# A change to a kernel

A Trainium2 kernel in Tile for eight cores. Each change is traced through the code before it is run; then its result is given, and at the end why.

## The inputs

From the reference program:

~~~python
kernel_name = 'mk_vit_tower_cls_d1_tok_img1024_r4_31c033'
~~~

The reference program's inputs, by name, type and shape, before any split over the cores:

~~~text
x: bfloat16 [64, 3, 96, 96]
cls_tok: bfloat16 [1, 1, 256]
L0_tok_W: bfloat16 [256, 768]
L0_tok_b: bfloat16 [256]
L0_tok_pos_embd: bfloat16 [1, 36, 256]
L0_attn_Wq: bfloat16 [256, 256]
L0_attn_Wk: bfloat16 [256, 256]
L0_attn_Wv: bfloat16 [256, 256]
L0_attn_Wo: bfloat16 [256, 256]
L0_ffn_gate_w: bfloat16 [16, 256]
L0_ffn_gate_bias: bfloat16 [16]
L0_ffn_w1: bfloat16 [16, 128, 256]
L0_ffn_w2: bfloat16 [16, 256, 128]
L0_ffn_w3: bfloat16 [16, 128, 256]
L0_ffn_ws1: bfloat16 [128, 256]
L0_ffn_ws2: bfloat16 [256, 128]
L0_ffn_ws3: bfloat16 [128, 256]
~~~

## The kernel

This version passes the check below.

~~~python
from contextlib import ExitStack
from concourse import bass, mybir
from concourse.replica_groups import get_cc_xor_peer_info
BF = mybir.dt.bfloat16
F32 = mybir.dt.float32
ALU = mybir.AluOpType
ACTF = mybir.ActivationFunctionType
AX = mybir.AxisListType
ET = mybir.EngineType
TILES = [(0, 3), (3, 3), (6, 2)]
ROWS = [(0, 40), (40, 128), (168, 128)]
BIG = 1.0e30
def input_shard_spec():
    e = ("core_a", "core_b", "hbm")
    return {
        "x": (e, None, None, None),
        "L0_ffn_w1": (e, None, None),
        "L0_ffn_w2": (e, None, None),
        "L0_ffn_w3": (e, None, None),
    }
def kernel(tc, ins, outs):
    nc = tc.nc
    ins = {k: v[tuple(slice(None) for _ in v.shape)] for k, v in ins.items()}
    out = outs[0][:, :, :]
    x = ins["x"]
    PE, V, S, G = nc.tensor, nc.vector, nc.scalar, nc.gpsimd
    with ExitStack() as ctx:
        const = ctx.enter_context(tc.tile_pool(name="const", bufs=1))
        work = ctx.enter_context(tc.tile_pool(name="work", bufs=2))
        small = ctx.enter_context(tc.tile_pool(name="small", bufs=6))
        hpool = ctx.enter_context(tc.tile_pool(name="hp", bufs=17))
        dpool = ctx.enter_context(tc.tile_pool(name="dram", bufs=1, space=bass.MemoryType.DRAM))
        psh = ctx.enter_context(tc.psum_pool(name="psh", bufs=1))
        psb = ctx.enter_context(tc.psum_pool(name="psb", bufs=1))
        turns, order = [0], [0, 1, 2, 3, 4]
        def ps(shape, dt=F32, bank=None):
            if bank is None:
                bank = order[turns[0] % 5]
                turns[0] += 1
            return psb.tile(shape, dt, name=f"b{bank}", tag=f"b{bank}")
        def f32(t):
            names = "abcde"[:len(t.shape) - 1]
            return t.rearrange(f"p {' '.join(names)} -> p ({' '.join(names)})").bitcast(F32)
        xs = const.tile([96, 3, 768], BF, name="xs")
        xv = x.rearrange("b c h w -> (b c h w)").rearrange("(j p f) -> p j f", j=3, p=96)
        for j in range(3):
            nc.sync.dma_start(out=xs[:, j, :], in_=xv[:, j, :])
        W_sb = const.tile([128, 2, 768], BF, name="W_sb")
        Wt_ = ins["L0_tok_W"].rearrange("(a p) d -> p a d", p=128)
        for k0 in (0, 384):
            nc.sync.dma_start(out=W_sb[:, :, k0:k0 + 384], in_=Wt_[:, :, k0:k0 + 384])
        w13 = const.tile([128, 2, 2, 256], BF, name="w13")
        w2n = const.tile([128, 2, 2, 128], BF, name="w2n")
        nc.sync.dma_start(out=w13[:, 0], in_=ins["L0_ffn_w1"].rearrange("e i d -> i e d"))
        nc.sync.dma_start(out=w13[:, 1], in_=ins["L0_ffn_w3"].rearrange("e i d -> i e d"))
        nc.sync.dma_start(out=w2n[:], in_=ins["L0_ffn_w2"].rearrange("e (a p) i -> p e a i", p=128))
        wz = const.tile([128, 256], BF, name="wz")
        V.memset(wz[:], 0.0)
        zt = const.tile([128, 1], F32, name="zt")
        V.memset(zt[:], 0.0)
        posb = const.tile([128, 256], BF, name="posb")
        V.memset(posb[:], 0.0)
        nc.sync.dma_start(out=posb[0:1, :], in_=ins["cls_tok"][0])
        nc.sync.dma_start(out=posb[1:37, :], in_=ins["L0_tok_pos_embd"][0])
        nc.sync.dma_start(out=posb[37:38, :], in_=ins["L0_tok_b"].unsqueeze(0))
        Wq = const.tile([128, 2, 256], BF, name="Wq")
        Wk = const.tile([128, 2, 256], BF, name="Wk")
        Wv = const.tile([128, 2, 256], BF, name="Wv")
        Wo = const.tile([128, 2, 256], BF, name="Wo")
        for t, n in ((Wk, "Wk"), (Wq, "Wq"), (Wv, "Wv"), (Wo, "Wo")):
            nc.sync.dma_start(out=t[:], in_=ins["L0_attn_" + n].rearrange("(a p) d -> p a d", p=128))
        gw = const.tile([16, 256], BF, name="gw")
        nc.sync.dma_start(out=gw[:], in_=ins["L0_ffn_gate_w"])
        gbias = const.tile([128, 16], BF, name="gbias")
        nc.sync.dma_start(out=gbias[:], in_=ins["L0_ffn_gate_bias"].partition_broadcast(128))
        ws13 = const.tile([128, 2, 256], BF, name="ws13")
        ws2 = const.tile([128, 2, 128], BF, name="ws2")
        nc.sync.dma_start(out=ws13[:, 0], in_=ins["L0_ffn_ws1"])
        nc.sync.dma_start(out=ws13[:, 1], in_=ins["L0_ffn_ws3"])
        nc.sync.dma_start(out=ws2[:], in_=ins["L0_ffn_ws2"].rearrange("(a p) i -> p a i", p=128))
        ident = const.tile([128, 128], BF, name="ident")
        G.memset(f32(ident[:]), 0.0)
        G.affine_select(out=ident[:], in_=ident[:], compare_op=ALU.not_equal, fill=1.0,
                        base=0, pattern=[[-1, 128]], channel_multiplier=1)
        nident = const.tile([128, 128], BF, name="nident")
        G.memset(f32(nident[:]), 0.0)
        G.affine_select(out=nident[:], in_=nident[:], compare_op=ALU.not_equal, fill=-1.0,
                        base=0, pattern=[[-1, 128]], channel_multiplier=1)
        sel_t = const.tile([128, 296], BF, name="sel")
        G.memset(sel_t[:].bitcast(F32), 0.0)
        sel = sel_t[:].rearrange("p (b n) -> p b n", n=37)
        G.affine_select(out=sel, in_=sel, compare_op=ALU.not_equal, fill=1.0,
                        base=-37, pattern=[[0, 8], [0, 37]], channel_multiplier=1)
        G.memset(sel[:, :, 0:1], 0.0)
        for r in (0, 64):
            G.affine_select(out=sel, in_=sel, compare_op=ALU.not_equal, fill=1.0,
                            base=-r, pattern=[[0, 8], [-1, 37]], channel_multiplier=1)
        patchT = const.tile([128, 6, 8, 37], BF, name="patchT")
        G.memset(patchT[:, :, :, 0:1], 0.0)
        mhalf = const.tile([128, 1], F32, name="mhalf")
        G.memset(mhalf[:], -0.5)
        hm = const.tile([128, 8], F32, name="hm")
        G.memset(hm[:], 1.0)
        G.affine_select(out=hm[:], in_=hm[:], compare_op=ALU.is_ge, fill=0.0,
                        base=0, pattern=[[-16, 8]], channel_multiplier=1)
        G.affine_select(out=hm[:], in_=hm[:], compare_op=ALU.is_ge, fill=0.0,
                        base=15, pattern=[[16, 8]], channel_multiplier=-1)
        hm4 = const.tile([128, 4], F32, name="hm4")
        G.tensor_tensor(out=hm4[:], in0=hm[:, 0:4], in1=hm[:, 4:8], op=ALU.add)
        cmask = const.tile([128, 37], BF, name="cmask")
        G.memset(cmask[:], 0.0)
        for r in (0, 64):
            G.affine_select(out=cmask[r:r + 64], in_=cmask[r:r + 64], compare_op=ALU.is_ge, fill=-BIG,
                            base=0, pattern=[[-1, 37]], channel_multiplier=1)
        pexp = []
        for T in range(3):
            t = const.tile([111, 18, 37], BF, name=f"pexp{T}")
            G.memset(t[:, 16:18, :], 0.0)
            pexp.append(t)
        qz = const.tile([128, 2, 8 * 148], BF, name="qz")
        V.memset(qz[:], 0.0)
        ptz = [const.tile([111, 6, 462], BF, name=f"ptz{T}") for T in range(3)]
        for T in range(2):
            S.copy(out=ptz[T][:, :, :350].bitcast(F32), in_=zt[:111].unsqueeze(2).broadcast_to([111, 6, 175]))
        vexp_t = const.tile([111, 8 * 306], BF, name="vexp")
        vexp = vexp_t[:].rearrange("p (b r g d) -> p b r g d", b=8, r=3, g=6)
        vsb = const.tile([128, 3, 3, 6, 17], BF, name="vsb")
        vdram = dpool.tile([296, 3, 6, 17], BF, name="vdram")
        gb05 = const.tile([128, 16], F32, name="gb05")
        mv2 = const.tile([128, 2, 2], F32, name="mv2")
        rs2 = const.tile([128, 2], F32, name="rs2")
        gs8 = const.tile([128, 3, 8], F32, name="gs8")
        ob = const.tile([128, 3, 256], BF, name="ob")
        oall = const.tile([128, 3, 7, 256], BF, name="oall")
        G.memset(ptz[2][:, :, :240].bitcast(F32), 0.0)
        G.memset(vexp_t[:].bitcast(F32), 0.0)
        G.memset(vsb[:, :, :, 5, 0:16], 0.0)
        G.memset(vsb[:, :, :, :, 16], 1.0)
        G.memset(gs8[:], -BIG)
        def filler(n, rhs, K, bank=None):
            if n:
                fill = ps([128, 256], F32, bank)
                for _ in range(n):
                    PE.matmul(fill[:], lhsT=wz[:K, 0:128], rhs=rhs, start=True, stop=True, skip_group_check=True)
        filler(10, wz[:], 128)
        xsv = xs[:].rearrange("p j (ph wp pw) -> p j wp ph pw", ph=8, wp=6)
        xg = const.tile([96, 3, 6, 8, 16], BF, name="xg")
        for j in range(3):
            V.tensor_copy(out=xg[:, j], in_=xsv[:, j])
        pT4 = patchT[:].rearrange("p (c u) b n -> p c u b n", u=2)
        pTf = patchT[:].rearrange("p k b n -> p k (b n)")
        sel_f = sel_t[:]
        WT = const.tile([128, 6, 2, 128], BF, name="WT")
        WTf = WT[:].rearrange("p k a e -> p k (a e)")
        gT = const.tile([128, 2, 16], BF, name="gT")
        wmine = const.tile([128, 2, 6, 128], BF, name="wmine")
        h_ps = []
        with tc.manual_schedule(engines={ET.PE, ET.Activation, ET.DVE}):
            px = [ps([128, 8, 3, 6, 2], BF, wp) if wp < 5 else psh.tile([128, 8, 3, 6, 2], BF, name="x5", tag="h2")
                  for wp in range(6)]
            for j in range(3):
                for wp in range(6):
                    pf = px[wp][:].rearrange("p b c h u -> p (b c h u)")
                    PE.transpose(pf[:, j * 96:(j + 1) * 96],
                                 xg[:, j, wp].rearrange("p a b -> p (a b)"), ident[0:96, 0:96])
            for wp in range(6):
                for u in range(2):
                    dst = pT4[:, :, u, :, 1 + wp:37:6]
                    src = px[wp][:, :, :, :, u].rearrange("p b c h -> p c b h")
                    (V.tensor_copy if wp in (0, 2) else S.copy)(out=dst, in_=src)
            for k0 in (0, 3):
                p = psh.tile([128, 3, 2, 128], BF, name=f"w{k0}", tag=f"h{k0 // 3}")
                for k in range(3):
                    for a in range(2):
                        PE.transpose(p[:, k, a, :], W_sb[:, a, (k0 + k) * 128:(k0 + k + 1) * 128], ident[:])
                V.tensor_copy(out=WT[:, k0:k0 + 3], in_=p[:])
            def own_weights(e, bank):
                p = ps([128, 6, 128], BF, bank)
                for m in range(2):
                    for a in range(2):
                        PE.transpose(p[:, 2 * m + a], w13[:, m, e, a * 128:(a + 1) * 128], ident[:])
                for a in range(2):
                    PE.transpose(p[:, 4 + a], w2n[:, e, a, :], ident[:])
                return p
            for T in range(3):
                h_ps.append(psh.tile([128, 256], F32, name=f"h{T}", tag=f"h{T}"))
            for T, (t0, P) in enumerate(ROWS):
                for k in range(6):
                    PE.matmul(h_ps[T][:P, :], lhsT=pTf[:, k, t0:t0 + P], rhs=WTf[:, k, :], start=(k == 0), stop=False)
                PE.matmul(h_ps[T][:P, :], lhsT=sel_f[:, t0:t0 + P], rhs=posb[:], start=False, stop=True)
                if T == 0:
                    S.copy(out=wmine[:, 0], in_=own_weights(0, 0)[:])
            p = ps([128, 2, 16], BF, 4)
            for a in range(2):
                PE.transpose(p[:, a], gw[:, a * 128:(a + 1) * 128], ident[:16, :16])
            S.copy(out=gT[:], in_=p[:])
            own1 = own_weights(1, 2)
            filler(3, WT[:, 0].rearrange("p a e -> p (a e)"), 128)
        walls = [const.tile([128, 8, 768], BF, name=f"wall{e}") for e in range(2)]
        def broadcast(e):
            with tc.collective(replica_groups=[list(range(8))], shared_outs=[walls[e][:]], sems=1) as cc:
                inc = cc.remote_dma_broadcast_einops(walls[e][:], wmine[:, e].rearrange("p s i -> p (s i)"),
                                                     remote_sem=cc.sems[0], repeat="R p f -> S p R f")
                cc.wait_inc(cc.sems[0], inc, acquire=[walls[e][:]])
        broadcast(0)
        xnT = const.tile([128, 2, 296], BF, name="xnT")
        x2T = const.tile([128, 2, 296], BF, name="x2T")
        kT = const.tile([128, 2, 296], BF, name="kT")
        oT = const.tile([128, 2, 296], BF, name="oT")
        kexp = const.tile([128, 2, 4, 296], BF, name="kexp")
        sts, mvs, rss, nbs, xcs, xns = {}, {}, {}, {}, {}, {}
        sps, mxs, qps, os_, rcs, ons = {}, {}, {}, {}, {}, {}
        def span(T):
            b0, ni = TILES[T]
            return b0, ni, ni * 37, b0 * 37
        def rows(T):
            return ROWS[T]
        def stats(T):
            stats_a(T)
            stats_b(T)
        def stats_a(T):
            P = rows(T)[1]
            st = small.tile([128, 6], F32, name="st")
            V.bn_stats(out=st[:P], in_=h_ps[T][:P, :])
            sts[T] = st
        def stats_b(T):
            stats_c(T)
            stats_d(T)
        def stats_c(T):
            P, st = rows(T)[1], sts[T]
            mv = small.tile([128, 2], F32, name="mv")
            V.bn_aggr(out=mv[:P], in_=st[:P])
            mvs[T] = mv
        def stats_d(T):
            P, mv = rows(T)[1], mvs[T]
            rs = small.tile([128, 1], F32, name="rs")
            V.tensor_scalar(out=mv[:P, 1:2], in0=mv[:P, 1:2], scalar1=1e-5, scalar2=None, op0=ALU.add)
            G.tensor_tensor(out=rs[:P], in0=mv[:P, 1:2], in1=mhalf[:P], op=ALU.pow)
            rss[T] = rs
        def negmean(T, eng=V):
            P = rows(T)[1]
            nb = small.tile([128, 1], F32, name="nb")
            eng.tensor_scalar(out=nb[:P], in0=mvs[T][:P, 0:1], scalar1=rss[T][:P], scalar2=-1.0, op0=ALU.mult, op1=ALU.mult)
            nbs[T] = nb
        def norm(T, act=False):
            P = rows(T)[1]
            xn = work.tile([128, 256], BF, name="xn", bufs=3)
            if act:
                S.activation(out=xn[:P], in_=h_ps[T][:P, :], func=ACTF.Identity, scale=rss[T][:P], bias=nbs[T][:P])
            else:
                V.tensor_scalar(out=xn[:P], in0=h_ps[T][:P, :], scalar1=mvs[T][:P, 0:1], scalar2=rss[T][:P],
                                op0=ALU.subtract, op1=ALU.mult)
            xns[T] = xn
        def center(T, act=False):
            P = rows(T)[1]
            xc = work.tile([128, 256], F32, name="xc", bufs=2)
            if act:
                nb = small.tile([128, 1], F32, name="nb")
                V.tensor_scalar(out=nb[:P], in0=mvs[T][:P, 0:1], scalar1=-1.0, scalar2=None, op0=ALU.mult)
                S.activation(out=xc[:P], in_=h_ps[T][:P, :], func=ACTF.Identity, bias=nb[:P])
            else:
                V.tensor_scalar(out=xc[:P], in0=h_ps[T][:P, :], scalar1=mvs[T][:P, 0:1], scalar2=None, op0=ALU.subtract)
            xcs[T] = xc
        def unit(T):
            P = rows(T)[1]
            xn = work.tile([128, 256], BF, name="xn", bufs=3)
            V.tensor_scalar(out=xn[:P], in0=xcs[T][:P], scalar1=rss[T][:P], scalar2=None, op0=ALU.mult)
            xns[T] = xn
        def turn(T, dst, copy, bank):
            t0, P = rows(T)
            p = ps([128, 2, 128], BF, bank)
            for a in range(2):
                PE.transpose(p[:, a, :P], xns[T][:P, a * 128:(a + 1) * 128], ident[:P, :P])
            copy(out=dst[:, :, t0:t0 + P], in_=p[:, :, :P])
        def values(T, bank, copy):
            values_out(T, values_mm(T, bank), copy)
        def values_mm(T, bank):
            t0, P = rows(T)
            p = ps([128, 256], F32, bank)
            for a in range(2):
                PE.matmul(p[:P], lhsT=xnT[:, a, t0:t0 + P], rhs=Wv[:, a, :], start=(a == 0), stop=(a == 1))
            return p
        def values_out(T, p, copy):
            t0, P = rows(T)
            copy(out=vsb[:P, T, :, 0:5, 0:16], in_=p[:P, 0:240].rearrange("p (g r d) -> p r g d", r=3, d=16))
            copy(out=vsb[:P, T, 0, 5, 0:16], in_=p[:P, 240:256])
            nc.sync.dma_start(out=vdram[t0:t0 + P], in_=vsb[:P, T])
        def spread_values(lo, hi):
            for r in range(3):
                nc.sync.dma_start(out=vexp[r * 37:(r + 1) * 37, lo:hi, r].rearrange("k b g d -> k b (g d)"),
                                  in_=vdram[lo * 37:hi * 37, r].rearrange("(b k) g d -> k b (g d)", k=37))
        def projection(W, c, bank):
            p = ps([128, 296], F32, bank)
            for a in range(2):
                PE.matmul(p[:], lhsT=W[:, a, c * 128:(c + 1) * 128], rhs=xnT[:, a, :], start=(a == 0), stop=(a == 1))
            return p
        def mask_keys(c, ms):
            for m in ms:
                V.tensor_scalar(out=kexp[:, c, m, :], in0=kT[:, c, :], scalar1=hm4[:, m:m + 1], scalar2=None, op0=ALU.mult)
        def mask_keys_pool(c, m):
            G.tensor_tensor(out=kexp[:, c, m, :], in0=kT[:, c, :], in1=hm4[:, m:m + 1].broadcast_to([128, 296]), op=ALU.mult)
        def spread_queries(c):
            S.mul(out=qz[:, c].rearrange("p (b s) -> p b s", s=148)[:, :, :37],
                  in_=qps[c][:].rearrange("p (b t) -> p b t", t=37), mul=0.25)
        def scores(T, j, bank):
            b0, ni, P, t0 = span(T)
            s = ps([111, 2, 4, 37], F32, bank)
            PE.matmul(s[:P].rearrange("p c m k -> p (c m k)"), lhsT=sel_t[64 * j:64 * j + 64, t0:t0 + P],
                      rhs=cmask[64 * j:64 * j + 64].unsqueeze(1).broadcast_to([64, 8, 37]), start=True, stop=True)
            sps[T, j] = s
        def scores_of(T, j, c):
            b0, ni, P, t0 = span(T)
            for i in range(ni):
                b = b0 + i
                PE.matmul(sps[T, j][:P, c].rearrange("p m k -> p (m k)"),
                          lhsT=qz[64 * j:64 * j + 64, c, b * 148 - 37 * i:b * 148 - 37 * i + P],
                          rhs=kexp[64 * j:64 * j + 64, c, :, b * 37:(b + 1) * 37],
                          start=False, stop=True, skip_group_check=True)
        def maxima(T, j):
            P = span(T)[2]
            mx = small.tile([111, 8], BF, name="mx")
            V.tensor_reduce(out=mx[:P], in_=sps[T, j][:P].rearrange("p c m k -> p (c m) k"), axis=AX.X, op=ALU.max)
            mxs[T, j] = mx
        def shift(T, j):
            P = span(T)[2]
            PE.matmul(sps[T, j][:P].rearrange("p c m k -> p (c m k)"), lhsT=nident[:P, :P],
                      rhs=mxs[T, j][:P].unsqueeze(2).broadcast_to([P, 8, 37]), start=False, stop=True, skip_group_check=True)
        def exps(T, j):
            P = span(T)[2]
            S.activation(out=pexp[T][:P, 0:16].rearrange("p (c j m) k -> p c j m k", j=2, m=4)[:, :, j],
                         in_=sps[T, j][:P], func=ACTF.Exp)
        def probsT(T, bank, copies):
            P, ni = span(T)[2], span(T)[1]
            pef = pexp[T][:].rearrange("p h k -> p (h k)")
            pt = ps([111, 6, 112], BF, bank)
            for g in range(6):
                PE.transpose(pt[:, g, :P], pef[:P, g * 111:g * 111 + 111], ident[:P, :P])
            dst = ptz[T][:, :, :148 * ni].rearrange("p g (i s) -> p g i s", s=148)[:, :, :, :37]
            src = pt[:, :, 0:P].rearrange("p g (i t) -> p g i t", t=37)
            n = 6 // len(copies)
            for j, copy in enumerate(copies):
                copy(out=dst[:, j * n:(j + 1) * n], in_=src[:, j * n:(j + 1) * n])
        def attend(T, bank):
            b0, ni, P, t0 = span(T)
            o = ps([128, 18, 17], F32, bank)
            of = o[:].rearrange("p h d -> p (h d)")
            for g in range(6):
                for i in range(ni):
                    PE.matmul(of[:, g * 51:g * 51 + 51], lhsT=ptz[T][:, g, i * 111:i * 111 + 128],
                              rhs=vexp[:, b0 + i, :, g, :],
                              start=(i == 0), stop=(i == ni - 1))
            os_[T] = o
        def recip(T):
            P, o = span(T)[2], os_[T]
            rc = small.tile([111, 16], F32, name="rc")
            V.reciprocal(out=rc[:P], in_=o[:P, 0:16, 16])
            rcs[T] = rc
        def scale(T):
            P, o, rc = span(T)[2], os_[T], rcs[T]
            on = work.tile([111, 16, 16], BF, name="on", bufs=3)
            V.tensor_tensor(out=on[:P], in0=o[:P, 0:16, 0:16], in1=rc[:P].unsqueeze(2).broadcast_to([P, 16, 16]), op=ALU.mult)
            ons[T] = on
        def oturn(T, copy, bank):
            P, t0 = span(T)[2:]
            onf = ons[T][:].rearrange("p h d -> p (h d)")
            p = ps([128, 2, 112], BF, bank)
            for a in range(2):
                PE.transpose(p[:, a, :P], onf[:P, a * 128:(a + 1) * 128], ident[:P, :P])
            copy(out=oT[:, :, t0:t0 + P], in_=p[:, :, :P])
        def project(T):
            t0, P = rows(T)
            for a in range(2):
                PE.matmul(h_ps[T][:P, :], lhsT=oT[:, a, t0:t0 + P], rhs=Wo[:, a, :], start=False, stop=(a == 1), skip_group_check=True)
        wsT = const.tile([128, 6, 128], BF, name="wsT")
        def shared_weights(bank):
            p = ps([128, 6, 128], BF, bank)
            for s_ in range(6):
                m, a = divmod(s_, 2)
                PE.transpose(p[:, s_], ws13[:, m, a * 128:(a + 1) * 128] if m < 2 else ws2[:, a, :], ident[:])
            return p
        def gate_logits(T):
            t0, P = rows(T)
            for a in range(2):
                PE.matmul(lg[:P, T, :], lhsT=x2T[:, a, t0:t0 + P], rhs=gT[:, a, :], start=(a == 0), stop=(a == 1))
        Vc, Sc = V.tensor_copy, S.copy
        with tc.manual_schedule(engines={ET.PE, ET.Activation, ET.DVE, ET.Pool}):
            stats(0)
            stats(1)
            negmean(0)
            stats(2)
            norm(0, act=True)
            center(2, act=True)
            norm(1)
            turn(0, xnT, Sc, 0)
            G.tensor_scalar(out=gb05[:], in0=gbias[:], scalar1=0.5, scalar2=None, op0=ALU.add)
            S.copy(out=wmine[:, 1, 0:3], in_=own1[:, 0:3])
            filler(2, xns[0][:40, :], 40, 3)
            unit(2)
            turn(1, xnT, Sc, 1)
            v0 = values_mm(0, 4)
            t0, P = rows(2)
            for a, bank, copy in ((0, 0, Sc), (1, 1, Vc)):
                p = ps([128, 128], BF, bank)
                PE.transpose(p[:, :P], xns[2][:P, a * 128:(a + 1) * 128], ident[:P, :P])
                copy(out=xnT[:, a, t0:t0 + P], in_=p[:, :P])
            S.copy(out=wmine[:, 1, 3:6], in_=own1[:, 3:6])
            values_out(0, v0, Vc)
            values(1, 3, Vc)
            kp = [projection(Wk, 0, 1)]
            S.copy(out=kT[:, 0, :], in_=kp[0][:])
            mask_keys(0, (0, 1, 2))
            mask_keys_pool(0, 3)
            kp.append(projection(Wk, 1, 0))
            S.copy(out=kT[:, 1, :], in_=kp[1][:])
            mask_keys(1, (0, 1, 3))
            mask_keys_pool(1, 2)
            qps[0] = projection(Wq, 0, 2)
            spread_queries(0)
            values(2, 4, Sc)
            qps[1] = projection(Wq, 1, 3)
            spread_queries(1)
            spread_values(0, 4)
            spread_values(4, 8)
            scores(0, 0, 1)
            scores(0, 1, 0)
            scores_of(0, 0, 0)
            scores_of(0, 1, 0)
            scores(1, 0, 2)
            scores(1, 1, 3)
            scores_of(0, 0, 1)
            maxima(0, 0)
            scores_of(0, 1, 1)
            maxima(0, 1)
            for j in range(2):
                scores_of(1, j, 0)
                scores_of(1, j, 1)
                maxima(1, j)
            for j in range(2):
                shift(0, j)
                exps(0, j)
            for j in range(2):
                scores(2, j, (4, 1)[j])
                scores_of(2, j, 0)
                scores_of(2, j, 1)
                maxima(2, j)
            gate0 = small.tile([111, 1], BF, name="gate0")
            G.tensor_copy(out=gate0[:74], in_=mxs[2, 1][:74, 0:1])
            broadcast(1)
            for j in range(2):
                shift(1, j)
                exps(1, j)
            probsT(0, 0, (Vc,))
            for j in range(2):
                shift(2, j)
                exps(2, j)
            probsT(1, 2, (Vc,))
            attend(0, 3)
            recip(0)
            probsT(2, 1, (Sc,))
            attend(1, 4)
            scale(0)
            recip(1)
            oturn(0, Sc, 2)
            attend(2, 0)
            scale(1)
            recip(2)
            scale(2)
            oturn(1, Sc, 1)
            project(0)
            oturn(2, Sc, 3)
            tl = const.tile([1, 1], F32, name="tl")
            S.activation(out=tl[:], in_=pexp[2][0:1, 15, 0:1], func=ACTF.Silu)
            stats_a(0)
            stats_c(0)
            project(1)
            stats_a(1)
            stats_d(0)
            project(2)
            stats_a(2)
            for T in (1, 2):
                V.bn_aggr(out=mv2[:, T - 1], in_=sts[T][:])
                mvs[T], rss[T] = mv2[:, T - 1], rs2[:, T - 1:T]
            V.tensor_scalar(out=mv2[:, :, 1], in0=mv2[:, :, 1], scalar1=1e-5, scalar2=None, op0=ALU.add)
            G.tensor_tensor(out=rs2[:], in0=mv2[:, :, 1], in1=mhalf[:].broadcast_to([128, 2]), op=ALU.pow)
            center(1, act=True)
            center(2)
            norm(0)
            p = shared_weights(4)
            lg = ps([128, 3, 16], F32, 0)
            V.memset(lg[:, 0], 0.0)
            unit(1)
            unit(2)
            late = ons[2][:].rearrange("p h d -> p (h d)")[:74]
            filler(11, late, 74, 1)
            turn(0, x2T, Sc, 2)
            turn(1, x2T, Sc, 3)
            turn(2, x2T, Vc, 1)
            filler(2, late, 74, 2)
            gate_logits(0)
            gate_logits(1)
            gate_logits(2)
            V.tensor_copy(out=wsT[:, 0:3], in_=p[:, 0:3])
            V.tensor_copy(out=wsT[:, 3:6], in_=p[:, 3:6])
            N = 128
            th = const.tile([128, 3, 16], F32, name="th")
            S.activation(out=th[:N], in_=lg[:N], func=ACTF.Tanh, scale=0.5)
            sb = const.tile([128, 3, 4, 4], F32, name="sb")
            sbf = sb[:].rearrange("p t g e -> p t (g e)")
            V.scalar_tensor_tensor(out=sbf[:N], in0=th[:N], scalar=0.5, in1=gb05[:N].unsqueeze(1).broadcast_to([N, 3, 16]),
                                   op0=ALU.mult, op1=ALU.add)
            V.tensor_reduce(out=gs8[:N, :, 0:4], in_=sb[:N], axis=AX.X, op=ALU.max)
            m8 = const.tile([128, 3, 8], F32, name="m8")
            for T in range(3):
                V.max(out=m8[:N, T, :], in_=gs8[:N, T, :])
            V.memset(m8[:N, :, 2:8], -2 * BIG)
            gr = const.tile([128, 3, 8], F32, name="gr")
            for T in range(3):
                V.match_replace(out=gr[:N, T, :], in_to_replace=m8[:N, T, :], in_values=gs8[:N, T, :], imm_value=2 * BIG)
            pen = const.tile([128, 3, 4], F32, name="pen")
            V.tensor_scalar(out=pen[:N], in0=gr[:N, :, 0:4], scalar1=BIG, scalar2=-BIG, op0=ALU.is_lt, op1=ALU.mult)
            sm2 = const.tile([128, 3, 16], F32, name="sm2")
            V.tensor_tensor(out=sm2[:N].rearrange("p t (g e) -> p t g e", g=4), in0=sb[:N],
                            in1=pen[:N].unsqueeze(3).broadcast_to([N, 3, 4, 4]), op=ALU.add)
            n8 = const.tile([128, 3, 8], F32, name="n8")
            rep = const.tile([128, 3, 16], F32, name="rep")
            for T in range(3):
                V.max(out=n8[:N, T, :], in_=sm2[:N, T, :])
            V.memset(n8[:N, :, 4:8], -2 * BIG)
            for T in range(3):
                V.match_replace(out=rep[:N, T, :], in_to_replace=n8[:N, T, :], in_values=sm2[:N, T, :], imm_value=2 * BIG)
            sc = const.tile([128, 3, 16], F32, name="sc")
            sc_ins = G.tensor_scalar(out=sc[:N], in0=th[:N], scalar1=0.5, scalar2=0.5, op0=ALU.mult, op1=ALU.add)
            comb = const.tile([128, 3, 16], BF, name="comb")
            V.scalar_tensor_tensor(out=comb[:N], in0=rep[:N], scalar=BIG, in1=sc[:N], op0=ALU.is_gt, op1=ALU.mult)
            cT = const.tile([16, 296], BF, name="cT")
            cdram = dpool.tile([16, 296], BF, name="cdram")
            cball = const.tile([128, 16, 296], BF, name="cball")
            def spread_comb():
                p = ps([16, 296], BF)
                for T, (t0, P) in enumerate(ROWS):
                    PE.transpose(p[:, t0:t0 + P], comb[:P, T, :], ident[:P, :P])
                V.tensor_copy(out=cT[:], in_=p[:])
                nc.sync.dma_start(out=cdram[:], in_=cT[:])
                pairs = cdram[:].rearrange("(r e) t -> e r t", e=2)
                for k in range(4):
                    nc.sync.dma_start(out=cball[:, k * 4:(k + 1) * 4, :],
                                      in_=pairs[k // 2, k % 2 * 4:k % 2 * 4 + 4].partition_broadcast(128))
            wsrc = [walls[e // 8][:, e % 8, :] for e in range(16)]
            wsrc.append(wsT[:].rearrange("p s i -> p (s i)"))
            us, sls, hts = [], [], []
            turns[0], order[:] = 0, (2, 3, 1, 4, 0)
            def expert(e):
                w = wsrc[e]
                p1, p3 = ps([128, 296]), ps([128, 296])
                for p, o in ((p1, 0), (p3, 256)):
                    for a in range(2):
                        PE.matmul(p[:], lhsT=w[:, o + a * 128:o + (a + 1) * 128], rhs=x2T[:, a, :],
                                  start=(a == 0), stop=(a == 1))
                sl = hpool.tile([128, 296], BF, name="sl")
                S.activation(out=sl[:], in_=p1[:], func=ACTF.Silu)
                u = hpool.tile([128, 296], BF, name="u")
                S.copy(out=u[:], in_=p3[:])
                sls.append(sl)
                us.append(u)
            def hidden(*experts):
                for e in experts:
                    ht = hpool.tile([128, 296], BF, name="ht")
                    V.tensor_tensor(out=ht[:], in0=us[e][:], in1=sls[e][:], op=ALU.mult)
                    hts.append(ht)
            def weigh(*experts):
                for e in experts:
                    hc = hpool.tile([128, 296], BF, name="hc")
                    (G if e % 4 == 3 else V).tensor_tensor(out=hc[:], in0=cball[:, e], in1=hts[e][:], op=ALU.mult)
                    hts[e] = hc
            def y_matmul(T, e):
                t0 = rows(T)[0]
                PE.matmul(h_ps[T][:], lhsT=hts[e][:, t0:t0 + 128], rhs=wsrc[e][:, 512:768],
                          start=False, stop=(e == 15), skip_group_check=True)
            with tc.issue_after(sc_ins.ins):
                G.memset(f32(oall[:]), 0.0)
            for e in range(4):
                expert(e)
            hidden(0, 1)
            for e in range(4, 14):
                expert(e)
                if e == 5:
                    spread_comb()
                if e > 4:
                    hidden(e - 3)
            weigh(0, 1, 2, 3)
            expert(14)
            hidden(11, 12)
            weigh(4, 5, 6, 7)
            expert(15)
            hidden(13, 14)
            weigh(8, 9, 10, 11)
            expert(16)
            hidden(15, 16)
            weigh(12, 13, 14, 15)
            yt = ps([128, 2, 40])
            early, late = (16, *range(8)), range(8, 16)
            def yt_matmul(e):
                for a in range(2):
                    PE.matmul(yt[:, a, :], lhsT=wsrc[e][:, 512 + a * 128:512 + (a + 1) * 128], rhs=hts[e][:, 0:40],
                              start=(e == 16 and a == 0), stop=(e == 15), skip_group_check=True)
            for e in early:
                y_matmul(1, e)
            for e in early:
                y_matmul(2, e)
            for e in early:
                yt_matmul(e)
            for e in late:
                y_matmul(1, e)
            for e in late:
                yt_matmul(e)
            yts = const.tile([128, 2, 40], BF, name="yts")
            S.copy(out=yts[:], in_=yt[:])
            for e in late[:4]:
                y_matmul(2, e)
            for a in range(2):
                PE.matmul(h_ps[0][:40, a * 128:(a + 1) * 128], lhsT=yts[:, a, :], rhs=ident[:], start=False, stop=True,
                          skip_group_check=True)
            for e in late[4:]:
                y_matmul(2, e)
        ov = out.rearrange("(r b) n d -> r (b n) d", r=8)
        with tc.collective(replica_groups=[list(range(8))], shared_outs=[oall[:]], sems=5) as cc:
            done = {}
            for T in (1, 0, 2):
                t0, P = ROWS[T]
                (S.copy if T == 0 else V.tensor_copy)(out=ob[:P, T, :], in_=h_ps[T][:P, :])
                for arm in tc.SwitchCoreId([ET.Pool, ET.SP], n=256):
                    rank = arm.logical % 8
                    peers = [get_cc_xor_peer_info(arm.logical - rank + r, r, node_id_4=arm.node_id_4) for r in range(8)]
                    if rank == 0:
                        nc.sync.dma_start(out=ov[0, t0:t0 + P, :], in_=ob[:P, T, :])
                        cc.wait_entry_barrier(synchronizes=[oall[:, T]])
                        cc.wait_inc(cc.sems[T], sum(bin(p.peer_dma_mask).count("1") for p in peers[1:]),
                                    acquire=[oall[:, T]])
                        nc.sync.dma_start(out=ov[1:8, t0:t0 + P, :].rearrange("r p d -> p r d"), in_=oall[:P, T])
                    else:
                        p = peers[rank]
                        n = bin(p.peer_dma_mask).count("1")
                        sent = done.setdefault(n, (*cc.sems, None)[3 + len(done)])
                        cc.remote_dma(oall[:P, T, rank - 1, :], ob[:P, T, :], remote_sem=cc.sems[T], pid=p.peer_pid,
                                      routing_id=p.peer_routing_id, dma_engine_mask=p.peer_dma_mask, local_sem=sent)
                        cc.wait_inc(sent, n, acquire_for_writing=[ob[:P, T, :]], block_collective=T == 2)
~~~

## The check

Each version is built for the chip and then run in the instruction-level simulator with its race detector on. The run must end, and the outputs must be finite and agree with the reference within bounds. A version can fail by a data race, a semaphore race, a deadlock, NaN or inf, wrong values, a read of memory that it has not written, or a refusal by the build. The simulator fills memory that was never written with NaN and refuses most reads of bytes that still belong to an earlier tile. Tile gives a tile its slot at its first write; tiles of one tag take their slots in the order in which the code first writes them, while other ready work may be reordered; a deadlock over slots is found when the kernel is built.

## Change 1, to the kernel above

~~~diff
--- before.py
+++ after.py
@@ -234,8 +234,7 @@
         def stats_d(T):
             P, mv = rows(T)[1], mvs[T]
             rs = small.tile([128, 1], F32, name="rs")
-            V.tensor_scalar(out=mv[:P, 1:2], in0=mv[:P, 1:2], scalar1=1e-5, scalar2=None, op0=ALU.add)
-            G.tensor_tensor(out=rs[:P], in0=mv[:P, 1:2], in1=mhalf[:P], op=ALU.pow)
+            G.tensor_scalar(out=rs[:P], in0=mv[:P, 1:2], scalar1=1e-5, scalar2=-0.5, op0=ALU.add, op1=ALU.pow)
             rss[T] = rs
         def negmean(T, eng=V):
             P = rows(T)[1]
@@ -261,10 +260,13 @@
             else:
                 V.tensor_scalar(out=xc[:P], in0=h_ps[T][:P, :], scalar1=mvs[T][:P, 0:1], scalar2=None, op0=ALU.subtract)
             xcs[T] = xc
-        def unit(T):
+        def unit(T, act=False):
             P = rows(T)[1]
             xn = work.tile([128, 256], BF, name="xn", bufs=3)
-            V.tensor_scalar(out=xn[:P], in0=xcs[T][:P], scalar1=rss[T][:P], scalar2=None, op0=ALU.mult)
+            if act:
+                S.mul(out=xn[:P], in_=xcs[T][:P], mul=rss[T][:P])
+            else:
+                V.tensor_scalar(out=xn[:P], in0=xcs[T][:P], scalar1=rss[T][:P], scalar2=None, op0=ALU.mult)
             xns[T] = xn
         def turn(T, dst, copy, bank):
             t0, P = rows(T)
@@ -399,34 +401,34 @@
             turn(1, xnT, Sc, 1)
             v0 = values_mm(0, 4)
             t0, P = rows(2)
-            for a, bank, copy in ((0, 0, Sc), (1, 1, Vc)):
+            for a, bank, copy in ((0, 0, Sc), (1, 3, Vc)):
                 p = ps([128, 128], BF, bank)
                 PE.transpose(p[:, :P], xns[2][:P, a * 128:(a + 1) * 128], ident[:P, :P])
                 copy(out=xnT[:, a, t0:t0 + P], in_=p[:, :P])
             S.copy(out=wmine[:, 1, 3:6], in_=own1[:, 3:6])
             values_out(0, v0, Vc)
-            values(1, 3, Vc)
-            kp = [projection(Wk, 0, 1)]
+            values(1, 1, Vc)
+            kp = [projection(Wk, 0, 0)]
             S.copy(out=kT[:, 0, :], in_=kp[0][:])
             mask_keys(0, (0, 1, 2))
             mask_keys_pool(0, 3)
-            kp.append(projection(Wk, 1, 0))
+            kp.append(projection(Wk, 1, 3))
             S.copy(out=kT[:, 1, :], in_=kp[1][:])
             mask_keys(1, (0, 1, 3))
             mask_keys_pool(1, 2)
             qps[0] = projection(Wq, 0, 2)
             spread_queries(0)
             values(2, 4, Sc)
-            qps[1] = projection(Wq, 1, 3)
+            qps[1] = projection(Wq, 1, 1)
             spread_queries(1)
             spread_values(0, 4)
             spread_values(4, 8)
-            scores(0, 0, 1)
-            scores(0, 1, 0)
+            scores(0, 0, 0)
+            scores(0, 1, 3)
             scores_of(0, 0, 0)
             scores_of(0, 1, 0)
             scores(1, 0, 2)
-            scores(1, 1, 3)
+            scores(1, 1, 1)
             scores_of(0, 0, 1)
             maxima(0, 0)
             scores_of(0, 1, 1)
@@ -439,7 +441,7 @@
                 shift(0, j)
                 exps(0, j)
             for j in range(2):
-                scores(2, j, (4, 1)[j])
+                scores(2, j, (4, 0)[j])
                 scores_of(2, j, 0)
                 scores_of(2, j, 1)
                 maxima(2, j)
@@ -449,25 +451,25 @@
             for j in range(2):
                 shift(1, j)
                 exps(1, j)
-            probsT(0, 0, (Vc,))
+            probsT(0, 3, (Vc,))
             for j in range(2):
                 shift(2, j)
                 exps(2, j)
             probsT(1, 2, (Vc,))
-            attend(0, 3)
+            attend(0, 1)
             recip(0)
-            probsT(2, 1, (Sc,))
+            probsT(2, 0, (Sc,))
             attend(1, 4)
             scale(0)
             recip(1)
             oturn(0, Sc, 2)
-            attend(2, 0)
+            attend(2, 3)
             scale(1)
             recip(2)
             scale(2)
-            oturn(1, Sc, 1)
+            oturn(1, Sc, 0)
             project(0)
-            oturn(2, Sc, 3)
+            oturn(2, Sc, 1)
             tl = const.tile([1, 1], F32, name="tl")
             S.activation(out=tl[:], in_=pexp[2][0:1, 15, 0:1], func=ACTF.Silu)
             stats_a(0)
@@ -480,21 +482,20 @@
             for T in (1, 2):
                 V.bn_aggr(out=mv2[:, T - 1], in_=sts[T][:])
                 mvs[T], rss[T] = mv2[:, T - 1], rs2[:, T - 1:T]
-            V.tensor_scalar(out=mv2[:, :, 1], in0=mv2[:, :, 1], scalar1=1e-5, scalar2=None, op0=ALU.add)
-            G.tensor_tensor(out=rs2[:], in0=mv2[:, :, 1], in1=mhalf[:].broadcast_to([128, 2]), op=ALU.pow)
+            G.tensor_scalar(out=rs2[:], in0=mv2[:, :, 1], scalar1=1e-5, scalar2=-0.5, op0=ALU.add, op1=ALU.pow)
             center(1, act=True)
             center(2)
             norm(0)
             p = shared_weights(4)
             lg = ps([128, 3, 16], F32, 0)
             V.memset(lg[:, 0], 0.0)
-            unit(1)
+            unit(1, act=True)
             unit(2)
             late = ons[2][:].rearrange("p h d -> p (h d)")[:74]
             filler(11, late, 74, 1)
             turn(0, x2T, Sc, 2)
+            turn(2, x2T, Vc, 1)
             turn(1, x2T, Sc, 3)
-            turn(2, x2T, Vc, 1)
             filler(2, late, 74, 2)
             gate_logits(0)
             gate_logits(1)
@@ -598,11 +599,11 @@
             hidden(15, 16)
             weigh(12, 13, 14, 15)
             yt = ps([128, 2, 40])
-            early, late = (16, *range(8)), range(8, 16)
+            early, late = range(8), (16, *range(8, 16))
             def yt_matmul(e):
                 for a in range(2):
                     PE.matmul(yt[:, a, :], lhsT=wsrc[e][:, 512 + a * 128:512 + (a + 1) * 128], rhs=hts[e][:, 0:40],
-                              start=(e == 16 and a == 0), stop=(e == 15), skip_group_check=True)
+                              start=(e + a == 0), stop=(e == 15), skip_group_check=True)
             for e in early:
                 y_matmul(1, e)
             for e in early:
~~~

### Trace

1. The hunks in order.
- `stats_d`: the V add of 1e-5 into `mv` and the G pow against `mhalf` become one `G.tensor_scalar` (add, pow) from `mv[:P, 1:2]` to `rs`.
- `unit`: gains `act`, with `S.mul(... mul=rss[T][:P])`.
- First attention part: PSUM tags change. Second half of tile 2's transpose 1→3, `values(1)` 3→1, K projections 1,0→0,3, second Q projection 3→1, scores (0,0),(0,1),(1,1) to 0,3,1.
- `scores(2, j)` banks (4,1)→(4,0).
- `probsT`, `attend`, `oturn`: `probsT(0)` 3, `probsT(2)` 0, `attend(0)` 1, `attend(2)` 3, `oturn(1)` 0, `oturn(2)` 1.
- Second norm: fused pow for `rs2`, `unit(1, act=True)`, `turn(2)` before `turn(1)`.
- Tail: expert 16 moves from `early` to `late`; the start flag of `yt` becomes `e + a == 0`.

2. Fused pow. The operands of `G.tensor_scalar` are `mv[:P, 1:2]`, fp32 SBUF [P,1], and two immediates; the output `rs` is fp32 SBUF. No PSUM operand is involved, which the Trainium skill's PSUM page forbids for GpSimd. The kernel already issues a two-op `G.tensor_scalar` for `sc`, and pow already runs on G in tensor_tensor form. The Trainium skill does not say whether pow is accepted as the second op of this form, so a small build risk stays open. The value is (var + 1e-5)^-0.5, as before.

3. Does anybody need the variance with epsilon in `mv`? Readers of `mvs` are `negmean`, `norm` and `center`, and all take column `0:1`. Column 1 was read only by the pow. For `rs2`, the input `mv2[:, :, 1]` has shape [128,2] and `rs2[:]` is [128,2]; both columns are written by the two `V.bn_aggr` calls before it. `mhalf` is now written and never read, which removes a dependency and adds none.

4. The removed V instruction stood between `bn_aggr` and the G op. G now depends directly on `bn_aggr` through the tile `mv`, a read after write across engines that gets a semaphore. In trace order, `stats_c` precedes `stats_d` for each T, so G never waits on a later V instruction.

5. `unit(1, act=True)`. It reads `xcs[1]`, fp32 [128,256], written by `center(1, act=True)` on S, and `rss[1] = rs2[:, 0:1]`, fp32 [128,1]. The ScalarE page of the Trainium skill allows scale as a per-partition [128,1] pointer operand, and `norm(0, act=True)` passes one already through `activation`. Whether `S.mul` takes an access pattern for `mul` is not printed; the other use passes 0.25. The operation maps directly to ACTIVATE with scale, so refusal looks unlikely. `xn` has 3 buffers; the second round writes `norm(0)`, `unit(1)`, `unit(2)`, in unchanged order, after the first-round tiles were read by their transposes. S holds `center(1)`, then the mul that waits for G's `rs2`; G's wait is on V's `bn_aggr`, all earlier in the trace. No cycle.

6. Now banks, each with one slot. Could a manually ordered engine stop at a first write whose earlier tile is still read later in the trace? Follow each tag.
- b0: `turn(0)` (read by Sc), first half of tile 2's transpose (Sc), `kp[0]` (S copy to `kT`), `sps[0,0]`, `sps[2,1]`, `probsT(2)`, `oturn(1)`, `lg`.
- `sps[0,0]` is last read by `exps(0, 0)`, which is traced in the loop before `scores(2, 1, 0)`. `sps[2,1]` ends with `exps(2, 1)`, before `probsT(2, 0, ...)`. Its Sc copy precedes `oturn(1, Sc, 0)`, whose copy precedes `lg`.

7. b1: filler, `turn(1)` (Sc), `values(1, 1, Vc)`, `qps[1]`, `sps[1,1]`, `attend(0)`, `oturn(2)`, filler, `turn(2)`. `values(1)` is drained by the V copies inside `values_out` before `projection(Wq, 1, 1)`. `spread_queries(1)` comes before `scores(1, 1, 1)`. `exps(1, 1)` comes before `attend(0, 1)`. `recip(0)` and `scale(0)` both precede `oturn(2, Sc, 1)`. The eleven-matmul filler has no reader and is complete before `turn(2)` by the slot wait. This tag is clean.

8. b3: filler, second half of tile 2's transpose (Vc), `kp[1]`, `sps[0,1]`, `probsT(0)`, `attend(2)`, `turn(1)`. The S copy to `kT[:, 1]` precedes `scores(0, 1, 3)`; `exps(0, 1)` precedes `probsT(0, 3, ...)`; its Vc copy precedes `attend(2, 3)`; `recip(2)` and `scale(2)` precede `turn(1, x2T, Sc, 3)`. Every hand-over points backwards in the trace.

9. b2 and b4 for completeness: b2 holds `own1` (last copy `wmine[:, 1, 3:6]`), `qps[0]`, `sps[1,0]`, `probsT(1)`, `oturn(0)`, `turn(0)`, filler. b4 holds `v0`, `values(2)`, `sps[2,0]`, `attend(1)`, shared weights. `attend(1)` is read by `recip(1)` and `scale(1)` before `shared_weights(4)`. Expert 0 then takes b2 and b3, expert 1 takes b1 and b4 after the two `wsT` copies from b4, and expert 2 starts on b0 after tanh has read `lg`. The count of unnumbered `ps` calls is unchanged.

10. Swapped turns: `turn(2)` reads `xns[2]` from V and writes `x2T[:, :, 168:296]`; `turn(1)` writes 40:168. They are disjoint and both come before `gate_logits`.

11. Tail. `early` is 0..7, `late` is (16, 8, ..., 15), nine entries. `late[:4]` = 16, 8, 9, 10 and `late[4:]` = 11..15, so `h_ps[2]` receives 8 + 9 = 17 terms, and `h_ps[1]` likewise. `yt` gets 0..7 then 16, 8..15, again 17.

12. Does the start flag still fall on the first matmul of `yt`? The first call is `yt_matmul(0)`, a = 0: `e + a == 0` is true only there. That matmul writes 128 partitions, so the PSUM page's zero region is the whole bank on all four quadrants. For a = 1, e = 0, bits are clear on columns 40..79, so it overwrites; e = 1 adds in both halves. `stop` is at e = 15, still last. `hts[16]` comes from `hidden(15, 16)` and `wsrc[16]` from `wsT`, both earlier.

13. `yts` copies `yt` after the last `late` term, and the identity matmuls into `h_ps[0][:40]` have no start flag, so they add to the residual. The collectives, their semaphores and `ob` are untouched.

14. Weighing: no order, slot or value fault was found. The riskiest new access is `scores(2, 1)` writing bank 0 over `sps[0,0]`, closed by `exps(0, j)` in the loop traced before it. The remaining doubt is acceptance of pow in `G.tensor_scalar` and of a pointer `mul` in `S.mul`. The forecast is a pass.

Verdict before the run: it passes the check (chance of passing: 86 in 100).

### Result

The version was refused by the build.

~~~text
AssertionError: tensor_scalar on nc.gpsimd: op0=add and op1=pow must each be one of bypass, add, subtract, mult, max, min, is_equal, is_gt, is_ge, is_le, is_lt, the Pool engine's TENSOR_SCALAR op set (neuron-cc: NCC_IXCG966 "Instruction engine check failed (Pool)"; a bit-vector op pair is a Vector-engine-only form there, NCC_IBIR766). not_equal and the bit-vector ops run on nc.vector.tensor_scalar; divide, pow, mod and abs_max on neither engine's tensor_scalar
~~~

## Trying a fix

The message refuses a `tensor_scalar` on `nc.gpsimd` with `op0=add` and `op1=pow`: pow is outside the Pool op set it lists, and it adds that pow is on neither engine's `tensor_scalar`. Change 1 wrote this pair twice, in `stats_d` for `rs` and in the second norm for `rs2`; the build meets `stats(0)` first. Step 2 left acceptance open, while the kernel's precedent for pow was `G.tensor_tensor` against `mhalf`. Moving the call to V would not help. A repair that keeps the pow on Pool must supply the add and the power as separate instructions. A one-op `G.tensor_scalar` add, the form `gb05` uses, followed by the old `G.tensor_tensor` pow gives the same value and keeps the V add removed. Both places are mended, using `rs` and `rs2` as the intermediate.

~~~diff
--- before.py
+++ after.py
@@ -235,5 +235,6 @@
             P, mv = rows(T)[1], mvs[T]
             rs = small.tile([128, 1], F32, name="rs")
-            G.tensor_scalar(out=rs[:P], in0=mv[:P, 1:2], scalar1=1e-5, scalar2=-0.5, op0=ALU.add, op1=ALU.pow)
+            G.tensor_scalar(out=rs[:P], in0=mv[:P, 1:2], scalar1=1e-5, scalar2=None, op0=ALU.add)
+            G.tensor_tensor(out=rs[:P], in0=rs[:P], in1=mhalf[:P], op=ALU.pow)
             rss[T] = rs
         def negmean(T, eng=V):
@@ -483,5 +484,6 @@
                 V.bn_aggr(out=mv2[:, T - 1], in_=sts[T][:])
                 mvs[T], rss[T] = mv2[:, T - 1], rs2[:, T - 1:T]
-            G.tensor_scalar(out=rs2[:], in0=mv2[:, :, 1], scalar1=1e-5, scalar2=-0.5, op0=ALU.add, op1=ALU.pow)
+            G.tensor_scalar(out=rs2[:], in0=mv2[:, :, 1], scalar1=1e-5, scalar2=None, op0=ALU.add)
+            G.tensor_tensor(out=rs2[:], in0=rs2[:], in1=mhalf[:].broadcast_to([128, 2]), op=ALU.pow)
             center(1, act=True)
             center(2)
~~~

No `tensor_scalar` names pow any more, and both replacement forms already stand in the passing kernel. The Pool pow runs in place on the same partitions, and the dependence through `rs` and `rs2` is tracked; no tile or slot is added. The refusal may have hidden a second one, over the pointer `mul` of `S.mul` in `unit(1, act=True)`. The bank hand-overs recounted in steps 6 to 9 all point backwards, so a pass is likely. Chance of passing: 88 in 100.

The patched version passed the check.

The pass confirms that the build takes the add and the power as two Pool instructions, at both places together; neither hunk was run alone, and the patched version was not run on a chip. The patch cures the fault for the check. It gives up the single fused Pool instruction but keeps the add off V. The remaining `G.tensor_scalar` lines, for `gb05` and `sc`, use only add and mult.

## Why change 1 failed

The rule comes from the build's assertion: an operation accepted on Pool in one instruction form is not thereby accepted in another, since `tensor_scalar` has its own op set. Before the change the lines were protected by their split: the add ran alone in a `tensor_scalar` on V, and the power ran on G as a `tensor_tensor` with the constant tile `mhalf` as its second input.

On a chip. The build refuses this version, so no program exists and nothing reaches a chip.

The trace in hindsight. Step 2 went wrong in its weighing. It supported `op1=ALU.pow` with "The kernel already issues a two-op `G.tensor_scalar` for `sc`, and pow already runs on G in tensor_tensor form". The `sc` line uses only mult and add, and a `tensor_tensor` op says nothing of the `tensor_scalar` op set. The step left the build risk open but called it small on the strength of two different forms. Step 14 kept this as a remaining doubt but still forecast a pass and ranked bank 0 as the riskiest access.

The printed code gave a hint: a whole tile, `mhalf`, filled with -0.5, existed only to be the second tensor of the pow, beside a V add with a free `scalar2=None`. A constant tile where an immediate would do suggests that the immediate form was not available. The exact op set is not printed in the code.

The doubt in step 5 over `S.mul` with a pointer is closed for the check by the patched version, which keeps it. The bank and `yt` steps agree with that pass.

To carry over. When a change moves an op into another instruction form or onto another engine, check it against the op set of that form on that engine; `pow` working in `G.tensor_tensor` does not make it legal in a `tensor_scalar`, on Pool or on the Vector engine.
